# A change to a kernel

A Trainium2 kernel in raw Bass. Each change is traced through the code before it is run; then its result is given, and at the end why.

## The inputs

From the reference program:

~~~python
kernel_name = 'mk_gnn_ffn_d1_gnn_r8_4ca9d3'
~~~

The reference program's inputs, by name, type and shape:

~~~text
x: float32 [6250, 256]
src: int32 [206250]
dst: int32 [206250]
edge_type_16: int32 [206250]
L0_gnn_Wf: float32 [16, 256, 256]
L0_gnn_Wb: float32 [16, 256, 256]
L0_gnn_loop_weight: float32 [256, 256]
L0_gnn_forward_bias: float32 [256]
L0_gnn_backward_bias: float32 [256]
L0_gnn_self_bias: float32 [256]
L0_ffn_attention_mask: float32 [8, 1, 1, 512]
L0_ffn_wr: float32 [256, 1]
L0_ffn_br: float32 [1]
L0_ffn_w1: float32 [256, 1024]
L0_ffn_b1: float32 [1024]
L0_ffn_w2: float32 [1024, 256]
L0_ffn_b2: float32 [256]
~~~

## The kernel

This version passes the check below. Parts that the changes do not touch are left out, as marked.

~~~python
from contextlib import ExitStack
import numpy as np
import concourse.bass as bass
from concourse import mybir
F32 = mybir.dt.float32
BF16 = mybir.dt.bfloat16
I32 = mybir.dt.int32
ALU = mybir.AluOpType
ACT = mybir.ActivationFunctionType
AX = mybir.AxisListType
P = 128
TOP = 0x40000000
ROW_BITS = 17
LANE_BITS = 11
LANE = 1 << LANE_BITS
TILES = 34
HALF = TILES // 2
HIST = 336
EPS = 1e-5
def bits_as_float(v):
    return float(np.array([v], np.uint32).view(np.float32)[0])
def gnn_ffn_kernel(nc, x, src, dst, etype, wf, wb, loop_w, fwd_bias, bwd_bias, self_bias,
                   wr, br, w1, b1, w2, b2, table_f, table_b, x_self, out):
    N, D = x.shape
    E = src.shape[0]
    R = wf.shape[0]
    H = w1.shape[1]
    NB = -(-N // P)
    LAST = N - (NB - 1) * P
    KC = D // P
    HC = H // P
    PAD_ROW = N * R
    EP = 125
    EC = E // EP
    PADS = P - 1
    PASSES = NB
    KEYS = 107 * 16
    K_TOP = max(1, N // 2) - 1
    assert EP * EC == E and EC + PADS <= LANE and N <= 1 << 13 and D == 256
    assert NB % 7 == 0 and NB % 4 == 1
    assert PASSES * TILES * P >= E + NB * PADS and KEYS >= (PASSES + 1) * TILES
    SENTINEL = TOP | (NB << 24) | PAD_ROW
    PB = R * D // 512
    PARTS = 21
    ROW_STAGES = LANE_BITS * (LANE_BITS + 1) // 2 + 1
    ROW_PASSES = 10
    MERGE_PASSES = 4
    SPLIT = ROW_PASSES + 7 * MERGE_PASSES
    RING = 22
    SELF_AT = 6
    TURN_AT = PB - 2
    CHUNK = 7
    EARLY = 4
    NORMS = 2 * CHUNK
    assert (EARLY - 1) * NORMS + CHUNK == NB
    WAYS = 15
    with ExitStack() as ctx:
        def sb(name, shape, dt=F32):
            return ctx.enter_context(nc.sbuf_tensor(name, shape, dt))
        def pb(name, shape, dt=F32):
            return ctx.enter_context(nc.psum_tensor(name, shape, dt))
        def sem(name):
            return ctx.enter_context(nc.semaphore(name))
        h_mem = sb("h_mem", [P, NB * D])
        h = h_mem[:, :].rearrange("p (b d) -> p b d", d=D)
        acc_mem = sb("acc_mem", [P, NB * (D + 1)])
        acc = acc_mem[:, :].rearrange("p (b c) -> p b c", c=D + 1)
        skeys = acc_mem[:, 0:2 * LANE].rearrange("p (a f) -> p a f", a=2)
        skeys_i = skeys.bitcast(I32)
        HELD_AT = NB - 3 * LANE // D
# ... lines 71 to 73 left out
        work_i = [w.bitcast(I32) for w in work]
        typ_i = acc_mem[:, 4 * LANE:4 * LANE + EC].bitcast(I32)
        xt2 = acc_mem[:, 0:NB * KC * P].rearrange("p (b c n) -> p b c n", b=NB, c=KC)
        w_mem = sb("w_mem", [P, KC * R * D])
# ... lines 78 to 86 left out
        hid = oh_mem[:, 0:HC * 512].rearrange("p (c n) -> p c n", c=HC)
        stage = sb("stage", [P, 2, R * D // 2])
        keys = sb("keys", [P, PASSES * TILES + KEYS], I32)
        ends_i = [keys[:, a * EC:(a + 1) * EC] for a in range(2)]
        loop_sb = sb("loop_sb", [P, KC, D])
        ident = sb("ident", [P, P])
        iota_f = sb("iota_f", [P, P])
        xh = sb("xh", [P, 2, D])
        xts = sb("xts", [P, 2, KC, P])
        bias_bc = sb("bias_bc", [P, 4, D])
        first_at = [4 * LANE + EC]
        def first(size):
            first_at[0] += size
            return acc_mem[:, first_at[0] - size:first_at[0]]
        iota_i = first(P).bitcast(I32)
        one = first(1)
        blkmask = first(P)
        sel_hi = first(64)
        sel_lo = first(64)
        hist_s = first(P)
        hist_c = first(64)
        pad_i = first(P).bitcast(I32)
        sgn3 = sb("sgn3", [P, 3, 8])
        small_i = sb("small_i", [P, 16], I32)
        sgn = sb("sgn", [P, 8])
        sgn2 = sb("sgn2", [P, 8])
        padn = sb("padn", [P, 4])
        stats = stage[:, 1, 0:NB * 6].rearrange("p (b c) -> p b c", c=6)
        mv = sb("mv", [P, NB, 2])
        mneg = sb("mneg", [P, NB])
        rstd = sb("rstd", [P, NB])
        lt = sb("lt", [P, NB])
        rows_i = sb("rows_i", [P, 2, HALF + 3], I32)
        loc_i = sb("loc_i", [P, 2, HALF + 3], I32)
        loc_f = sb("loc_f", [P, 2, HALF + 3])
        pad_f = sb("pad_f", [P, 2, HALF + 3])
        blk_i = sb("blk_i", [1, 2, HALF + 3], I32)
        late_at = [0]
        def late(*shape):
            size = int(np.prod(shape))
            at = g_mem[:, late_at[0]:late_at[0] + size]
            late_at[0] += size
            return at if len(shape) == 1 else at.rearrange("p (a b) -> p a b", a=shape[0])
        inv = sb("inv", [P, NB])
        has = sb("has", [P, 2, NB])
        wts = late(NB)
        key_i = late(2, NB).bitcast(I32)
        key_f = late(2, NB)
        cmp_f = stage[:, 0, 0:WAYS * NB].rearrange("p (w b) -> p w b", w=WAYS)
        cnt_f = late(2, WAYS)
        steps_f = late(WAYS + 1)
        thr = sb("thr", [P, 4])
        tie = late(4, NB)
        wr_sb = sb("wr_sb", [P, KC])
        b1_sb = sb("b1_sb", [P, HC])
        br_sb = sb("br_sb", [P, 1])
        wsel = late(NB)
        y_kept = w_mem[:, KC * H + HC * D:KC * H + HC * D + EARLY * 4 * D].rearrange("p (b d) -> p b d", d=D)
        ybuf = late(8, D)
        tri = late(P)
        ones = late(P)
        bank = [pb(f"bank{n}", [P, 512]) for n in range(8)]
        ring = bank[0:4]
        pj = bank[4:6]
        ps_t = bank[6]
        ps_s = bank[7]
        names = ("x_in edges_in bias_in wf_in wb_in loop_in ffn_in const_ready dve_chain stats_ready "
                 "hot_ready hist_chunk hist_masked hist_sum hist_picked hist_total "
                 "keys_out keys_copied sorted_ready held_free stage_done xh_part xh_ready turned xt_ready "
                 "proj_done proj_out half_ready hot_parts onehots_ready mm_done added self_done h_ready "
                 "ring_out ring_in restored wt_done wt_ready cmp_ready cnt_done y_out loop_chain fin_steps folded zeroed hid_done hid_ready "
                 "y_done fin_ready gather_go blocks_go pool_const xt2_ready wt_mask").split()
        S = {n: sem(n) for n in names}
        stored = [sem("stored_lo"), sem("stored_hi")]
        stage_free = [sem("stage_free_lo"), sem("stage_free_hi")]
        gathered = [sem(f"gathered{n}") for n in range(HALF)]
        out_done = [sem("out_done0"), sem("out_done1")]
        block = ctx.enter_context(nc.Block())
        @block.sync
        def _(sp):
            for a in range(2):
                sp.sem_inc(stage_free[a], 1)
            sp.sem_inc(S["ring_in"], 16)
            sp.wait_ge(S["const_ready"], 1)
            sp.dma_start(h[:, 0:NB - 1, :], x[0:(NB - 1) * P, :].rearrange("(b p) d -> p b d", p=P)).then_inc(S["x_in"], 16)
            sp.dma_start(h[0:LAST, NB - 1, :], x[(NB - 1) * P:N, :]).then_inc(S["x_in"], 16)
            sp.dma_start(ends_i[0][0:EP, :], dst.rearrange("(p c) -> p c", c=EC)).then_inc(S["edges_in"], 16)
            sp.dma_start(ends_i[1][0:EP, :], src.rearrange("(p c) -> p c", c=EC)).then_inc(S["edges_in"], 16)
            for c in range(KC):
                sp.dma_start(wrel[:, c], wf[:, c * P:(c + 1) * P, :].rearrange("r p o -> p r o")).then_inc(S["wf_in"], 16)
            sp.dma_start(typ_i[0:EP, :], etype.rearrange("(p c) -> p c", c=EC)).then_inc(S["edges_in"], 16)
            for c in range(KC):
                sp.dma_start(loop_sb[:, c], loop_w[c * P:(c + 1) * P, :]).then_inc(S["loop_in"], 16)
                sp.dma_start(wr_sb[:, c:c + 1], wr[c * P:(c + 1) * P, :]).then_inc(S["bias_in"], 16)
            for n, b in enumerate((fwd_bias, bwd_bias, self_bias, b2)):
                sp.dma_start(bias_bc[:, n, :], b.rearrange("(a d) -> a d", a=1).broadcast_to([P, D])).then_inc(S["bias_in"], 16)
            sp.dma_start(b1_sb[:, :], b1.rearrange("(c p) -> p c", p=P), allow_slow_non_contiguous=True).then_inc(S["bias_in"], 16)
            sp.dma_start(br_sb[:, :], br.rearrange("(a d) -> a d", a=1).broadcast_to([P, 1])).then_inc(S["bias_in"], 16)
            def turn_ring(i, slot, following):
                at = h[:, RING + slot, :]
                sp.wait_ge(S["h_ready"], 2 * i + 3)
                sp.dma_start(x_self[bass.ds(i * P, P), :], at).then_inc(S["ring_out"], 16)
                if following:
                    sp.wait_ge(S["ring_out"], (i - RING + 1) * 16)
                    sp.dma_start(at, x[bass.ds((i + 2) * P, P), :]).then_inc(S["ring_in"], 16)
            def restore(start, stop):
                sp.dma_start(h[:, start:stop, :], x_self[start * P:stop * P, :].rearrange("(b p) d -> p b d", p=P)).then_inc(S["restored"], 16)
            def store_block(table, i, n, between=None):
                t = table.rearrange("(b p r) d -> b p (r d)", p=P, r=R)
                for a in range(2):
                    sp.wait_ge(S["proj_out"], n * PB + (a + 1) * (PB // 2) + 2)
                    sp.dma_start(t[bass.ds(i, 1), :, a * (R * D // 2):(a + 1) * (R * D // 2)].rearrange("a p f -> (a p) f"),
                                 stage[:, a, :]).then_inc(stored[a], 16)
                    sp.wait_ge(stored[a], (n + 1) * 16)
                    sp.sem_inc(stage_free[a], 1)
                    if a == 0 and between is not None:
                        between()
# ... lines 204 to 206 left out
            for c in range(KC):
                sp.dma_start(wrel[:, c], wb[:, c * P:(c + 1) * P, :].rearrange("r p o -> p r o")).then_inc(S["wb_in"], 16)
            with sp.Fori(0, RING) as i:
                store_block(table_b, i, i + NB)
# ... lines 211 to 213 left out
            sp.wait_ge(S["held_free"], 1)
            sp.dma_start(h[:, SPLIT + 2:NB - 1, :], x[(SPLIT + 2) * P:(NB - 1) * P, :].rearrange("(b p) d -> p b d", p=P)).then_inc(S["x_in"], 16)
            sp.dma_start(h[0:LAST, NB - 1, :], x[(NB - 1) * P:N, :]).then_inc(S["x_in"], 16)
            restore(RING + 2, SPLIT)
            for a in range(2):
# ... lines 219 to 224 left out
            sp.wait_ge(S["proj_done"], 2 * NB * PB)
            sp.dma_start(w1_sb, w1.rearrange("(c p) m -> p c m", p=P)).then_inc(S["ffn_in"], 16)
            sp.dma_start(w2_sb, w2.rearrange("(c p) o -> p c o", p=P)).then_inc(S["ffn_in"], 16)
            with sp.Fori(0, (NB - 1) // 2) as i:
                for a in range(2):
                    sp.wait_ge(S["fin_ready"], 2 * i + a + 2)
                    sp.dma_start(out[bass.ds(i * 2 * P + a * P, P), :], h[:, bass.ds(2 * i + a, 1), :].rearrange("p a d -> p (a d)")).then_inc(out_done[a], 16)
            sp.wait_ge(S["fin_ready"], NB + 1)
            sp.dma_start(out[(NB - 1) * P:N, :], h[0:LAST, NB - 1, :]).then_inc(out_done[0], 16)
            sp.wait_ge(out_done[0], ((NB - 1) // 2 + 1) * 16)
            sp.wait_ge(out_done[1], ((NB - 1) // 2) * 16)
        @block.gpsimd
        def _(pool):
            g = nc.gpsimd
            g.memset(h[:, NB - 1, :], 0.0).then_inc(S["const_ready"], 1)
            g.iota(iota_i[:, :], pattern=[[1, P]], base=0, channel_multiplier=0).then_inc(S["pool_const"], 1)
            g.iota(small_i[:, 0:8], pattern=[[0, 8]], base=0, channel_multiplier=1).then_inc(S["pool_const"], 1)
# ... lines 242 to 247 left out
            for hot in (hot_hi, hot_lo):
                for a in range(2):
                    g.memset(hot[:, a, HIST - 6:HIST, :], 0.0).then_inc(S["pool_const"], 1)
            pool.wait_ge(S["hist_chunk"], 2 * (EC // (HIST - 6)))
            g.memset(grow[:, :, D:D + 1], 1.0).then_inc(S["pool_const"], 1)
            def gather(table, i):
                for t in range(TILES):
                    half, s = t // HALF, t % HALF
                    pool.wait_ge(S["mm_done"], TILES * i + t + 1)
                    if s == 0:
                        pool.wait_ge(S["half_ready"], 2 * i + half + 1)
                    pool.sem_inc(S["gather_go"], 1)
                    g.indirect_dma_start(grow[:, s, 0:D], None, table,
                                         bass.IndirectOffsetOnAxis(rows_i[:, half, s:s + 1], 0)).then_inc(gathered[s], 16)
# ... lines 262 to 276 left out
        def _(act):
            a_ = nc.scalar
            act.sem_inc(S["proj_out"], 2)
            act.sem_inc(S["xt_ready"], 1)
            act.sem_inc(S["xt2_ready"], 1)
            act.sem_inc(S["y_out"], 4)
            act.wait_ge(S["stats_ready"], 1)
            def norm_block(i, n, at=None):
                act.wait_ge(S["turned"], n + 1)
                a_.activation(xh[:, 0, :], h[:, bass.ds(i if at is None else at, 1), :].rearrange("p a d -> p (a d)"), ACT.Identity,
                              bias=mneg[:, bass.ds(i, 1)]).then_inc(S["xh_part"], 1)
                act.wait_ge(S["xh_part"], n + 1)
                a_.activation(xh[:, 1, :], xh[:, 0, :], ACT.Copy, scale=rstd[:, bass.ds(i, 1)]).then_inc(S["xh_ready"], 1)
            def copy_turned(n, odd):
                act.wait_ge(S["turned"], n + 2)
                a_.activation(xts[:, odd, :, :].rearrange("p c n -> p (c n)"), ps_t[:, odd * KC * P:(odd + 1) * KC * P],
                              ACT.Copy).then_inc(S["xt_ready"], 1)
            def one_hots(i, half):
                act.wait_ge(S["half_ready"], 2 * i + half + 1)
                for s in range(HALF):
                    a_.activation(onehot[:, half, s, :], iota_f[:, :], ACT.Abs, bias=loc_f[:, half, s:s + 1]).then_inc(S["hot_parts"], 1)
                act.wait_ge(S["hot_parts"], (2 * i + half + 1) * HALF)
                both = onehot[:, half, :, :].rearrange("p s n -> p (s n)")
                a_.activation(both, both, ACT.Relu, scale=-1.0, bias=1.0).then_inc(S["onehots_ready"], 1)
            def project_out(n, following, odd, i=None, at=None):
                if following is not None:
                    norm_block(following, n + 1, at)
                for k in range(PB):
                    half, at = k // (PB // 2), k % (PB // 2) * 512
                    if k == TURN_AT and following is not None:
                        copy_turned(n + 1, 1 - odd)
                    act.wait_ge(S["proj_done"], n * PB + k + 1)
                    if at == 0:
                        act.wait_ge(stage_free[half], n + 1)
                    a_.activation(stage[:, half, at:at + 512], pj[k % 2][:, :], ACT.Copy).then_inc(S["proj_out"], 1)
                    if i is not None and k == 4:
                        one_hots(i + 1, 0)
                if i is not None:
                    one_hots(i + 1, 1)
            def project_pairs(start, stop, base):
                with act.Fori(start // 2, stop // 2) as j:
                    for a in range(2):
                        project_out(2 * j + a + base, 2 * j + a + 1, (a + base) % 2, 2 * j + a if base else None)
            norm_block(0, 0)
            copy_turned(0, 0)
            project_pairs(0, NB - 1, 0)
            project_out(NB - 1, 0, (NB - 1) % 2)
            for half in range(2):
                one_hots(0, half)
            project_pairs(0, RING, NB)
            def project_ring(i, a):
                act.wait_ge(S["ring_in"], (i + 1 - RING) * 16)
                project_out(i + NB, i + 1, (a + NB) % 2, i, RING + 1 - a)
            with act.Fori(RING // 2, SPLIT // 2) as j:
                for a in range(2):
                    project_ring(2 * j + a, a)
            project_ring(SPLIT, 0)
            act.wait_ge(S["x_in"], 64)
            project_out(SPLIT + 1 + NB, SPLIT + 2, (1 + NB) % 2, SPLIT + 1)
            project_pairs(SPLIT + 2, NB - 1, NB)
            project_out(2 * NB - 1, None, (2 * NB - 1) % 2, NB - 1)
            with act.Fori(0, NB // CHUNK) as c:
                act.wait_ge(S["folded"], c + 1)
                a_.activation(acc[:, bass.ds(c * CHUNK, CHUNK), :].rearrange("p b c -> p (b c)"),
                              iota_f[:, 0:1].broadcast_to([P, CHUNK * (D + 1)]), ACT.Copy).then_inc(S["zeroed"], 1)
            with act.Fori(PASSES, 2 * PASSES - 1) as i:
                for half in range(2):
                    one_hots(i + 1, half)
            def copy_late(i, odd):
                copy_turned(i + 2 * NB, odd)
                a_.activation(xt2[:, bass.ds(i, 1)].rearrange("p a c n -> p (a c n)"), ps_t[:, odd * KC * P:(odd + 1) * KC * P],
                              ACT.Copy).then_inc(S["xt2_ready"], 1)
            def hidden(g, width, between=None):
                for m in range(HC):
                    act.wait_ge(S["hid_done"], g * HC + m + 1)
                    a_.activation(hid[:, m, 0:width], bank[m % 2][:, 0:width], ACT.Gelu_apprx_tanh,
                                  bias=b1_sb[:, m:m + 1]).then_inc(S["hid_ready"], 1)
                    if between is not None:
                        between(m)
            def keep(g, between=None):
                for q in range(4):
                    if between is not None:
                        between(2 * q)
                    act.wait_ge(S["y_done"], 4 * g + q + 1)
                    a_.activation(y_kept[:, bass.ds(4 * g + q, 1), :].rearrange("p a d -> p (a d)"), bank[2 + q][:, 0:D],
                                  ACT.Copy).then_inc(S["y_out"], 1)
                    if between is not None:
                        between(2 * q + 1)
            act.wait_ge(S["stats_ready"], 2)
            norm_block(0, 2 * NB)
            for i in range(CHUNK):
                if i + 1 < CHUNK:
                    norm_block(i + 1, i + 1 + 2 * NB)
                copy_late(i, i % 2)
            act.wait_ge(S["ffn_in"], 32)
            with act.Fori(0, EARLY - 1) as g:
                def norm_next(n):
                    i = CHUNK + NORMS * g + n
                    if 0 < n <= NORMS:
                        copy_late(i - 1, (CHUNK + n - 1) % 2)
                    if n < NORMS:
                        if n % CHUNK == 0:
                            act.wait_ge(S["stats_ready"], 2 * g + n // CHUNK + 3)
                        norm_block(i, i + 2 * NB)
                hidden(g, 4 * P, norm_next)
                keep(g, lambda k: norm_next(HC + k))
            hidden(EARLY - 1, 4 * P)
            keep(EARLY - 1)
            with act.Fori(EARLY, NB // 4) as g:
                act.wait_ge(S["y_done"], 4 * g)
                hidden(g, 4 * P)
            act.wait_ge(S["y_done"], NB - 1)
            hidden(NB // 4, P)
        @block.vector
        def _(dve):
            v = nc.vector
            links = [0]
            for name in ("h_ready", "fin_ready"):
                dve.sem_inc(S[name], 1)
            def link(*ins):
                for x_ in ins:
                    links[0] += 1
                    x_.then_inc(S["dve_chain"], 1)
                dve.wait_ge(S["dve_chain"], links[0])
            dve.wait_ge(S["pool_const"], 10)
            link(v.memset(skeys[:, :, :], bits_as_float(SENTINEL)),
                 v.tensor_copy(iota_f[:, :], iota_i[:, :]))
            def statistics(b):
                return v.bn_stats(stats[:, b, :], h[:, b, :])
            local = [0]
            def step(*ins):
                for x_ in ins:
                    local[0] += 1
                    x_.then_inc(S["loop_chain"], 1)
                dve.wait_ge(S["loop_chain"], local[0])
            def end_steps():
                local[0] = 0
                dve.sem_clear(S["loop_chain"])
            def finish_statistics(mean, var, neg, inv_std, t):
                step(v.tensor_scalar(neg, mean, -1.0, None, ALU.mult),
                     v.tensor_scalar(var, var, 1.0, EPS, ALU.mult, ALU.add))
                step(v.tensor_scalar(t.bitcast(I32), var.bitcast(I32), 1, None, ALU.logical_shift_right))
                step(v.tensor_scalar(inv_std.bitcast(I32), t.bitcast(I32), -1.0, float(0x5F3759DF), ALU.mult, ALU.add))
                for _ in range(3):
                    step(v.tensor_tensor(t, inv_std, inv_std, ALU.mult))
                    step(v.tensor_tensor(t, t, var, ALU.mult))
                    step(v.tensor_scalar(t, t, -0.5, 1.5, ALU.mult, ALU.add))
                    step(v.tensor_tensor(inv_std, inv_std, t, ALU.mult))
            dve.wait_ge(S["x_in"], 32)
            link(*[statistics(b) for b in range(NB)])
            link(*[v.bn_aggr(mv[:, b, :], stats[:, b, :]) for b in range(NB)])
            link(v.tensor_copy(inv[:, :], mv[:, :, 1]))
            finish_statistics(mv[:, :, 0], inv[:, :], mneg[:, :], rstd[:, :], lt[:, :])
            end_steps()
            v.tensor_copy(padn[:, 3:4], iota_f[:, 0:1]).then_inc(S["stats_ready"], 1)
            link(*[v.tensor_scalar(small_i[:, 8 + b:9 + b], small_i[:, b:b + 1], b, 1,
                                   ALU.logical_shift_right, ALU.bitwise_and) for b in range(7)])
            link(v.tensor_scalar(sgn[:, 0:7], small_i[:, 8:15], -2.0, 1.0, ALU.mult, ALU.add))
            link(v.tensor_tensor(sgn2[:, 1:7], sgn[:, 0:6], sgn[:, 1:7], ALU.mult))
            link(v.tensor_scalar(hist_s[:, :].bitcast(I32), iota_i[:, :], 3, None, ALU.logical_shift_right),
                 v.tensor_scalar(small_i[:, 8:9], small_i[:, 0:1], 3, None, ALU.logical_shift_right),
                 v.tensor_scalar(small_i[:, 9:10], small_i[:, 0:1], 7, None, ALU.bitwise_and),
                 v.tensor_scalar(hist_c[:, :].bitcast(I32), iota_i[:, 0:64], 7, None, ALU.bitwise_and))
            link(v.tensor_copy(padn[:, 0:2], small_i[:, 8:10]),
                 v.tensor_copy(iota_f[:, :], hist_s[:, :].bitcast(I32)),
                 v.tensor_copy(sel_lo, hist_c[:, :].bitcast(I32)))
            link(v.tensor_scalar(blkmask, iota_f[:, :], padn[:, 0:1], None, ALU.is_equal),
                 v.tensor_scalar(sel_hi, iota_f[:, 0:64], padn[:, 1:2], None, ALU.is_equal),
                 v.tensor_scalar(sel_lo, sel_lo, padn[:, 1:2], None, ALU.is_equal))
            link(v.tensor_copy(iota_f[:, :], iota_i[:, :]))
            dve.wait_ge(S["edges_in"], 48)
            W = HIST - 6
            for d in range(2):
                node = ends_i[d][0:EP, :]
                link(v.tensor_scalar(work_i[0][0:EP, 0:EC], node, 10, None, ALU.logical_shift_right),
                     v.tensor_scalar(work_i[1][0:EP, 0:EC], node, 7, 7, ALU.logical_shift_right, ALU.bitwise_and))
                for c in range(EC // W):
                    n = d * (EC // W) + c
                    if n >= 2:
                        dve.wait_ge(S["hist_chunk"], n - 1)
                    for digit, hot in ((0, hot_hi), (1, hot_lo)):
                        v.tensor_tensor(hot[0:EP, n % 2, 0:W, :],
                                        work_i[digit][0:EP, c * W:(c + 1) * W].unsqueeze(2).broadcast_to([EP, W, 8]),
                                        iota_f[0:EP, 0:8].unsqueeze(1).broadcast_to([EP, W, 8]),
                                        ALU.is_equal).then_inc(S["hot_ready"], 1)
                dve.wait_ge(S["hot_ready"], 2 * (d + 1) * (EC // W))
            for d in range(2):
                dve.wait_ge(S["hist_chunk"], 2 * (EC // W))
                v.tensor_tensor(hist_s[:, :], bank[d][:, 0:P], blkmask, ALU.mult).then_inc(S["hist_masked"], 1)
                dve.wait_ge(S["hist_sum"], d + 1)
                v.tensor_tensor(hist_c[:, :], bank[2][:, 0:64], sel_lo, ALU.mult).then_inc(S["hist_picked"], 1)
                dve.wait_ge(S["hist_total"], d + 1)
                link(v.tensor_scalar(small_i[0:64, 8:9], bank[3][0:64, 0:1], -1.0, None, ALU.mult))
                link(v.tensor_scalar(small_i[0:64, 9:10], small_i[0:64, 8:9], P - 1, None, ALU.bitwise_and))
                link(v.tensor_copy(padn[0:64, 0:1], small_i[0:64, 9:10]))
                link(v.tensor_scalar(small_i[0:64, 10:11], small_i[0:64, 0:1], 24, TOP, ALU.logical_shift_left, ALU.bitwise_or))
                link(v.tensor_tensor(hist_s[0:64, :].bitcast(I32), pad_i[0:64, :],
                                     small_i[0:64, 10:11].broadcast_to([64, P]), ALU.bitwise_or),
                     v.tensor_scalar(work[0][0:64, 0:P], iota_f[0:64, :], padn[0:64, 0:1], None, ALU.is_lt))
                link(v.copy_predicated(skeys[0:NB, d, EC:EC + PADS], work_i[0][0:NB, 0:PADS],
                                       hist_s[0:NB, 0:PADS]))
                link(v.tensor_scalar(work_i[0][0:EP, 0:EC], ends_i[d][0:EP, :], ROW_BITS, TOP,
                                     ALU.logical_shift_left, ALU.bitwise_or),
                     v.tensor_scalar(work_i[1][0:EP, 0:EC], ends_i[1 - d][0:EP, :], 4, None, ALU.logical_shift_left))
                link(v.tensor_tensor(work_i[0][0:EP, 0:EC], work_i[0][0:EP, 0:EC], work_i[1][0:EP, 0:EC], ALU.bitwise_or))
                link(v.tensor_tensor(skeys_i[0:EP, d, 0:EC], work_i[0][0:EP, 0:EC], typ_i[0:EP, :], ALU.bitwise_or))
            link(v.memset(sgn3[:, :, :], 1.0))
            link(v.tensor_copy(sgn3[:, 0, 0:5], sgn2[:, 1:6]),
# ... lines 485 to 490 left out
            def other():
                nonlocal flips
                flips += 1
                return bufs[flips % 2]
            def put(ins):
                nonlocal count
                count += 1
                ins.then_inc(done, 1)
            def ready():
                if count:
                    dve.wait_ge(done, count)
            def directed_half(m, k, r, to):
                a, b = (y.rearrange("p (g r h t l) -> p g r h t l", r=2, h=1 << (m - 1 - k), t=2, l=1 << k)
                        for y in (cur, to))
                put(v.tensor_tensor(b[:, :, r, :, r, :], a[:, :, r, :, 0, :], a[:, :, r, :, 1, :], ALU.min))
                put(v.tensor_tensor(b[:, :, r, :, 1 - r, :], a[:, :, r, :, 0, :], a[:, :, r, :, 1, :], ALU.max))
            def ascend_half(k, which, to):
                a, b = (y.rearrange("p (h t l) -> p h t l", t=2, l=1 << k) for y in (cur, to))
                put(v.tensor_tensor(b[:, :, which, :], a[:, :, 0, :], a[:, :, 1, :], (ALU.min, ALU.max)[which]))
            def ascend(k, to=None):
                nonlocal cur
                ready()
                to = other() if to is None else to
                for which in range(2):
                    ascend_half(k, which, to)
                cur = to
            def negate(sign):
                nonlocal cur
                ready()
                to = other()
                put(v.tensor_scalar(to, cur, sign, None, ALU.mult))
                cur = to
            def turn():
                nonlocal cur
                ready()
                to = other()
                put(v.transpose(to, cur))
                cur = to
            def quadrants(bit):
                nonlocal cur
                ready()
                to = other()
                for q in range(4):
                    w = q ^ bit
                    put(v.tensor_scalar(to[32 * q:32 * q + 32], cur[32 * w:32 * w + 32], -1.0, None, ALU.mult))
                ready()
                put(v.tensor_tensor(to, cur, to, ALU.min))
                cur = to
# ... lines 539 to 541 left out
            def row_half(n, lanes):
# ... lines 543 to 560 left out
                if half == 1:
                    cur = to
                    if final:
                        ready()
                        dve.sem_clear(done)
            def only_from(c, least, step):
                nonlocal cur, count, flips
                ready()
                was = cur, count, flips
                with dve.If(c >= least):
                    step()
                now = cur, count, flips
                with dve.Else():
                    if now[2] % 2 != was[2] % 2:
                        v.tensor_copy(now[0], was[0]).then_inc(done, now[1] - was[1])
                    else:
                        dve.sem_inc(done, now[1] - was[1])
# ... lines 578 to 612 left out
            def copy_keys(d, q, source):
                dve.wait_ge(S["keys_out"], 4 * d + q + 1)
                to = keys[:, d * PASSES * TILES:d * PASSES * TILES + KEYS].rearrange("p (r c) -> p c r", c=16)
                v.tensor_copy(to[:, 4 * q:4 * q + 4, :],
                              source[:, :].bitcast(I32).rearrange("p (c r) -> p c r", c=4)[:, :, 0:KEYS // 16]).then_inc(S["keys_copied"], 1)
# ... lines 618 to 638 left out
            def load_blocks(i, half):
                dve.wait_ge(S["half_ready"], 2 * i + half + 1)
                dve.sem_inc(S["blocks_go"], 1)
                _, blocks = nc.values_load_multi_w_load_instructions(
                    blk_i[0:1, half, 0:HALF], engines=(mybir.EngineType.DVE,), min_val=0, max_val=NB - 1,
                    skip_runtime_bounds_check_because="the block is masked to six bits and clamped to the last one")
                return blocks
            def add_tile(i, t, blk):
                dve.wait_ge(S["mm_done"], TILES * i + t + HALF + 1)
                dve.wait_ge(S["added"], TILES * i + t + 4)
                to = acc[:, bass.ds(blk, 1), :].rearrange("p a c -> p (a c)")
                v.tensor_tensor(to, ring[t % 4][:, 0:D + 1], to, ALU.add).then_inc(S["added"], 1)
            def self_loop(i, at):
                hb = h[:, bass.ds(at, 1), :].rearrange("p a d -> p (a d)")
                dve.wait_ge(S["self_done"], i + 1)
                v.scalar_tensor_tensor(out=hb, in0=ps_s[:, 0:D], scalar=2.0, in1=hb, op0=ALU.mult, op1=ALU.add).then_inc(S["h_ready"], 1)
                dve.wait_ge(S["h_ready"], 2 * i + 2)
                v.tensor_tensor(hb, hb, bias_bc[:, 2, :], ALU.add).then_inc(S["h_ready"], 1)
            def add_tiles(i, between=None, at=None):
                for half in range(2):
                    blocks = load_blocks(i, half)
                    for s in range(HALF):
                        t = half * HALF + s
                        add_tile(i, t, blocks[s])
                        if between is not None:
                            between(t)
                        if t == SELF_AT and at is not None:
                            self_loop(i, at)
                    stage_half(i + 1, half, 10 * (i + 1) + 5 * half)
            dve.wait_ge(S["bias_in"], (KC + 6) * 16)
            bufs = [held[:, 1, :], held[:, 2, :]]
            for i in range(ROW_PASSES):
                def sort_rows(t):
                    n = i * 14 + t // 2
                    if t % 2 == 1 and t < 28 and n < 2 * ROW_STAGES:
                        row_half(n, held[:, 0, :])
                add_tiles(i, sort_rows, i)
            def merge_passes(start, stop, ringed):
                with dve.Fori(start, stop) as c:
                    for a in range(MERGE_PASSES):
                        def merge(t):
                            n = 11 * a + t // 3
                            if t % 3 == 1 and n < 2 * PARTS:
                                merge_half(c, n // 2, n % 2, held[:, 0, :])
                        i = ROW_PASSES + MERGE_PASSES * c + a
                        add_tiles(i, merge, RING + a % 2 if ringed else i)
            merge_passes(0, (RING - ROW_PASSES) // MERGE_PASSES, False)
            merge_passes((RING - ROW_PASSES) // MERGE_PASSES, 7, True)
# ... lines 687 to 695 left out
            def fold_scales(d):
                dve.wait_ge(S["added"], (d + 1) * PASSES * TILES + 4)
                dve.wait_ge(S["h_ready"], 2 * NB + 1)
                link(v.tensor_scalar(inv[:, :], acc[:, :, D], 1.0, None, ALU.max),
                     v.tensor_scalar(has[:, d, :], acc[:, :, D], 1.0, None, ALU.min))
                link(v.reciprocal(inv[:, :], inv[:, :]))
                link(v.tensor_tensor(inv[:, :], inv[:, :], has[:, d, :], ALU.mult))
            def fold_sums(c):
                rows = [h[:, bass.ds(c * CHUNK + b, 1), :].rearrange("p a d -> p (a d)") for b in range(CHUNK)]
                step(*[v.scalar_tensor_tensor(
                    out=rows[b], in0=acc[:, bass.ds(c * CHUNK + b, 1), 0:D].rearrange("p a d -> p (a d)"),
                    scalar=inv[:, bass.ds(c * CHUNK + b, 1)], in1=rows[b], op0=ALU.mult, op1=ALU.add) for b in range(CHUNK)])
                return rows
            def fold_bias(d, i):
                hb = h[:, bass.ds(i, 1), :].rearrange("p a d -> p (a d)")
                return v.scalar_tensor_tensor(out=hb, in0=bias_bc[:, d, :], scalar=has[:, d, bass.ds(i, 1)], in1=hb,
                                              op0=ALU.mult, op1=ALU.add)
            dve.wait_ge(S["restored"], 3 * 16)
            fold_scales(0)
            with dve.Fori(0, NB // CHUNK) as c:
                fold_sums(c)
                end_steps()
                v.tensor_copy(padn[:, 3:4], iota_f[:, 0:1]).then_inc(S["folded"], 1)
            dve.wait_ge(S["zeroed"], NB // CHUNK)
            with dve.Fori(PASSES, 2 * PASSES) as i:
                def bias_on_the_way(t):
                    if t == SELF_AT:
                        fold_bias(0, i - PASSES).then_inc(S["h_ready"], 1)
                add_tiles(i, bias_on_the_way)
            dve.wait_ge(S["h_ready"], 3 * NB + 1)
            fold_scales(1)
            with dve.Fori(0, NB // CHUNK) as c:
                rows = fold_sums(c)
                step(*[fold_bias(1, c * CHUNK + b) for b in range(CHUNK)])
                step(*[v.bn_stats(stats[:, b, :], rows[b]) for b in range(CHUNK)])
                step(*[v.bn_aggr(mv[:, b, :], stats[:, b, :]) for b in range(CHUNK)])
                step(v.tensor_copy(lt[:, 0:CHUNK], mv[:, 0:CHUNK, 1]))
                finish_statistics(mv[:, 0:CHUNK, 0], lt[:, 0:CHUNK], mneg[:, bass.ds(c * CHUNK, CHUNK)],
                                  rstd[:, bass.ds(c * CHUNK, CHUNK)], lt[:, CHUNK:2 * CHUNK])
                end_steps()
                v.tensor_copy(padn[:, 3:4], iota_f[:, 0:1]).then_inc(S["stats_ready"], 1)
            dve.wait_ge(S["wt_done"], NB)
            link(v.tensor_scalar(wts[:, :], ps_s[:, 0:NB], br_sb[:, 0:1], None, ALU.add))
            link(v.tensor_scalar(wts[:, :], wts[:, :], 0.0, None, ALU.add))
            wt_i = wts[:, :].bitcast(I32)
            link(v.tensor_scalar(key_i[:, 0, :], wt_i, 31, None, ALU.arith_shift_right))
            link(v.tensor_scalar(key_i[:, 0, :], key_i[:, 0, :], -(1 << 31), None, ALU.bitwise_or))
            link(v.tensor_tensor(key_i[:, 0, :], key_i[:, 0, :], wt_i, ALU.bitwise_xor))
            link(v.tensor_scalar(key_i[:, 1, :], key_i[:, 0, :], 0xFFFF, None, ALU.bitwise_and))
            link(v.tensor_scalar(key_i[:, 0, :], key_i[:, 0, :], 16, 0xFFFF, ALU.logical_shift_right, ALU.bitwise_and))
            link(v.tensor_copy(key_f[:, :, :], key_i[:, :, :]))
            link(v.tensor_scalar(key_f[:, 0, NB - 1:NB], key_f[:, 0, NB - 1:NB], 1.0, None, ALU.add))
            link(v.tensor_scalar(thr[:, 2:3], small_i[:, 0:1], float(LAST), None, ALU.is_lt))
            link(v.tensor_scalar(key_f[:, 0, NB - 1:NB], key_f[:, 0, NB - 1:NB], thr[:, 2:3], -1.0, ALU.mult, ALU.add))
            link(v.tensor_scalar(steps_f[:, 0:WAYS], iota_f[:, 1:WAYS + 1], 1.0, None, ALU.mult))
            rounds = 0
            for phase in range(2):
# ... lines 753 to 759 left out
                link(v.memset(thr[:, 0:1], 0.0))
                for step in (4096.0, 256.0, 16.0, 1.0):
                    link(v.tensor_scalar(cnt_f[:, 0, :], steps_f[:, 0:WAYS], step, thr[:, 0:1], ALU.mult, ALU.add))
                    link(v.tensor_tensor(cmp_f, key_f[:, 0, :].unsqueeze(1).broadcast_to([P, WAYS, NB]),
                                         cnt_f[:, 0, :].unsqueeze(2).broadcast_to([P, WAYS, NB]), ALU.is_ge))
                    v.tensor_reduce(cnt_f[:, 1, :], cmp_f, AX.X, ALU.add).then_inc(S["wt_ready"], 1)
                    rounds += 1
                    dve.wait_ge(S["cnt_done"], rounds)
                    link(v.tensor_scalar(cnt_f[:, 1, :], ps_t[:, 0:WAYS], float(K_TOP), step, ALU.is_ge, ALU.mult))
                    link(v.tensor_reduce(thr[:, 1:2], cnt_f[:, 1, :], AX.X, ALU.add))
                    link(v.tensor_tensor(thr[:, 0:1], thr[:, 0:1], thr[:, 1:2], ALU.add))
# ... lines 771 to 785 left out
            def finish_blocks(g, seconds):
                n = len(seconds)
                rows = [h[:, bass.ds(4 * g + q, 1), :].rearrange("p a d -> p (a d)") for q in range(n)]
                for q in range(n):
                    v.tensor_scalar(ybuf[:, q, :], rows[q], mneg[:, bass.ds(4 * g + q, 1)], rstd[:, bass.ds(4 * g + q, 1)],
                                    ALU.add, ALU.mult).then_inc(S["fin_steps"], 1)
                dve.wait_ge(S["fin_steps"], 12 * g + n)
                for q in range(n):
                    v.tensor_tensor(rows[q], rows[q], ybuf[:, q, :], ALU.add).then_inc(S["fin_steps"], 1)
                for q in range(n):
                    dve.wait_ge(S["y_done"], 4 * g + q + 1)
                    v.tensor_tensor(ybuf[:, 4 + q, :], seconds[q], bias_bc[:, 3, :], ALU.add).then_inc(S["fin_steps"], 1)
                dve.wait_ge(S["fin_steps"], 12 * g + 3 * n)
                for q in range(n):
                    v.scalar_tensor_tensor(out=rows[q], in0=ybuf[:, 4 + q, :], scalar=wsel[:, bass.ds(4 * g + q, 1)],
                                           in1=rows[q], op0=ALU.mult, op1=ALU.add).then_inc(S["fin_ready"], 1)
                dve.wait_ge(S["fin_ready"], 4 * g + n + 1)
            dve.wait_ge(S["y_out"], 4 * EARLY + 4)
# ... lines 804 to 809 left out
        def _(pe):
# ... lines 811 to 813 left out
            def count_chunk(n):
                d, c, W = n // 5, n % 5, HIST // 16
                pe.wait_ge(S["hot_ready"], 2 * n + 2)
                for k in range(W):
                    last = te.matmul(bank[d][:, 0:P], hot_hi[0:EP, n % 2, 16 * k:16 * k + 16, :].rearrange("p c v -> p (c v)"),
                                     hot_lo[0:EP, n % 2, 16 * k:16 * k + 16, :].rearrange("p c v -> p (c v)"),
                                     start=c == 0 and k == 0, stop=c == 4 and k == W - 1)
                last.then_inc(S["hist_chunk"], 1)
            def pick_counts(n):
                d = n // 2
                if n % 2 == 0:
                    pe.wait_ge(S["hist_masked"], d + 1)
                    te.matmul(bank[2][:, 0:64], hist_s[:, :], sel_hi, start=True, stop=True).then_inc(S["hist_sum"], 1)
                else:
                    pe.wait_ge(S["hist_picked"], d + 1)
                    te.matmul(bank[3][0:64, 0:1], hist_c[:, :], one, start=True, stop=True).then_inc(S["hist_total"], 1)
            def turn_block(n, odd):
                pe.wait_ge(S["xh_ready"], n + 1)
                for c in range(KC):
                    at = (odd * KC + c) * P
                    last = te.transpose(ps_t[:, at:at + P], xh[:, 1, c * P:(c + 1) * P], ident[:, :])
                last.then_inc(S["turned"], 1)
            def project_bank(n, k, odd):
                pe.wait_ge(S["proj_out"], PB * n + k + 1)
                for c in range(KC):
                    last = te.matmul(pj[k % 2][:, :], xts[:, odd, c, :], wrel[:, c, 2 * k:2 * k + 2, :].rearrange("p r o -> p (r o)"),
                                     start=c == 0, stop=c == KC - 1)
                last.then_inc(S["proj_done"], 1)
            def project(n, odd, between=None):
                pe.wait_ge(S["xt_ready"], n + 2)
                for k in range(PB):
                    if k == TURN_AT:
                        turn_block(n + 1, 1 - odd)
                    project_bank(n, k, odd)
                    if between is not None:
                        between(k)
            pe.wait_ge(S["pool_const"], 10)
            turn_block(0, 0)
            pe.wait_ge(S["wf_in"], KC * 16)
            for i in range(6):
                def count_between(k):
                    if i < 5 and k % 4 == 3:
                        count_chunk(2 * i + k // 4)
                    if i == 5 and k % 2 == 1:
                        pick_counts(k // 2)
# ... lines 859 to 863 left out
            def turn_keys(d, lanes, q, to):
                for c in range(4):
                    at = (4 * q + c) * P
                    last = te.transpose(to[:, c * P:(c + 1) * P], lanes[:, at:at + P], ident[:, :])
                last.then_inc(S["keys_out"], 1)
# ... lines 869 to 871 left out
            def sum_tile(i, t):
                half, s = t // HALF, t % HALF
                if s == 0:
                    pe.wait_ge(S["onehots_ready"], 2 * i + half + 1)
                pe.wait_ge(S["added"], TILES * i + t + (3 if t < 2 else 1))
                pe.wait_ge(gathered[s], 32 * i + 16 * half + 16)
                te.matmul(ring[t % 4][:, 0:D + 1], onehot[:, half, s, :], grow[:, s, :], start=True, stop=True).then_inc(S["mm_done"], 1)
            pe.wait_ge(S["wb_in"], KC * 16)
            pe.wait_ge(S["loop_in"], KC * 16)
            def forward_pass(i, odd, turn_next):
                n = i + NB
# ... lines 883 to 912 left out
            def router(i, odd):
                pe.wait_ge(S["xt2_ready"], i + 2)
                for k in range(KC):
                    last = te.matmul(ps_s[:, bass.ds(i, 1)], xts[:, odd, k, :], wr_sb[:, k:k + 1],
                                     start=k == 0, stop=k == KC - 1)
                last.then_inc(S["wt_done"], 1)
            def turn_late(i, odd):
                pe.wait_ge(S["xt2_ready"], i + 1)
                turn_block(i + 2 * NB, odd)
            def count_round(n):
                if n == 0:
                    pe.wait_ge(S["pool_const"], 13)
                pe.wait_ge(S["wt_ready"], n + 1)
                if n < 8:
                    te.matmul(ps_t[:, 0:WAYS], ones[:, :], cnt_f[:, 1, :], start=True, stop=True).then_inc(S["cnt_done"], 1)
                else:
                    te.matmul(ps_t[:, 0:2 * NB], ones[:, :], tie[:, 0:2, :].rearrange("p a b -> p (a b)"), start=True, stop=True)
                    te.matmul(ps_t[:, 2 * NB:3 * NB], tri[:, :], tie[:, 1, :], start=True, stop=True).then_inc(S["cnt_done"], 1)
# ... lines 931 to 955 left out
            for i in range(CHUNK + 1):
                if i < CHUNK:
                    turn_late(i, i % 2)
                if i > 0:
                    router(i - 1, (i - 1) % 2)
            pe.wait_ge(S["ffn_in"], 32)
            with pe.Fori(0, EARLY - 1) as g:
                def norm_next(n):
                    i = CHUNK + NORMS * g + n
                    if 1 < n <= NORMS + 1:
                        router(i - 2, (CHUNK + n) % 2)
                    if 0 < n <= NORMS:
                        turn_late(i - 1, (CHUNK + n - 1) % 2)
# ... lines 969 to 975 left out
INS = {"x": "x", "src": "src", "dst": "dst", "etype": "edge_type_16", "wf": "L0_gnn_Wf", "wb": "L0_gnn_Wb",
# ... lines 977 to 979 left out
def kernel(**inputs):
# ... lines 981 to 984 left out
    for name, given in INS.items():
        a = np.ascontiguousarray(inputs[given])
        arrays[f"in_{name}"] = a
        args[name] = nc.dram_tensor(f"in_{name}", a.shape, mybir.dt.from_np(a.dtype), kind="ExternalInput").ap()
    n, d = inputs["x"].shape
    rels = inputs["L0_gnn_Wf"].shape[0]
    rows = -(-n // P) * P * rels
    for name in ("table_f", "table_b"):
        args[name] = nc.dram_tensor(name, (rows, d), F32).ap()
    args["x_self"] = nc.dram_tensor("x_self", (-(-n // P) * P, d), F32).ap()
    args["out"] = nc.dram_tensor("out_0", (n, d), F32, kind="ExternalOutput").ap()
# ... lines 996 to 999 left out
~~~

## The check

Each version is built for the chip and then run in the instruction-level simulator with its race detector on. The run must end, and the outputs must be finite and agree with the reference within bounds. A version can fail by a data race, a semaphore race, a deadlock, NaN or inf, wrong values, a read of memory that it has not written, or a refusal by the build. The simulator fills memory that was never written with NaN and refuses most reads of bytes that still belong to an earlier tile.

## Change 1, to the kernel above

~~~diff
--- before.py
+++ after.py
@@ -49,6 +49,7 @@
     RING = 22
     SELF_AT = 6
     TURN_AT = PB - 2
+    AHEAD = 14
     CHUNK = 7
     EARLY = 4
     NORMS = 2 * CHUNK
@@ -106,12 +107,13 @@
         hist_s = first(P)
         hist_c = first(64)
         pad_i = first(P).bitcast(I32)
+        stats = first(NB * 6).rearrange("p (b c) -> p b c", c=6)
         sgn3 = sb("sgn3", [P, 3, 8])
         small_i = sb("small_i", [P, 16], I32)
         sgn = sb("sgn", [P, 8])
         sgn2 = sb("sgn2", [P, 8])
         padn = sb("padn", [P, 4])
-        stats = stage[:, 1, 0:NB * 6].rearrange("p (b c) -> p b c", c=6)
+        stats2 = stage[:, 1, 0:CHUNK * 6].rearrange("p (b c) -> p b c", c=6)
         mv = sb("mv", [P, NB, 2])
         mneg = sb("mneg", [P, NB])
         rstd = sb("rstd", [P, NB])
@@ -167,14 +169,15 @@
             for a in range(2):
                 sp.sem_inc(stage_free[a], 1)
             sp.sem_inc(S["ring_in"], 16)
-            sp.wait_ge(S["const_ready"], 1)
-            sp.dma_start(h[:, 0:NB - 1, :], x[0:(NB - 1) * P, :].rearrange("(b p) d -> p b d", p=P)).then_inc(S["x_in"], 16)
-            sp.dma_start(h[0:LAST, NB - 1, :], x[(NB - 1) * P:N, :]).then_inc(S["x_in"], 16)
+            sp.dma_start(h[:, 0:AHEAD, :], x[0:AHEAD * P, :].rearrange("(b p) d -> p b d", p=P)).then_inc(S["x_in"], 16)
             sp.dma_start(ends_i[0][0:EP, :], dst.rearrange("(p c) -> p c", c=EC)).then_inc(S["edges_in"], 16)
-            sp.dma_start(ends_i[1][0:EP, :], src.rearrange("(p c) -> p c", c=EC)).then_inc(S["edges_in"], 16)
             for c in range(KC):
                 sp.dma_start(wrel[:, c], wf[:, c * P:(c + 1) * P, :].rearrange("r p o -> p r o")).then_inc(S["wf_in"], 16)
+            sp.dma_start(ends_i[1][0:EP, :], src.rearrange("(p c) -> p c", c=EC)).then_inc(S["edges_in"], 16)
             sp.dma_start(typ_i[0:EP, :], etype.rearrange("(p c) -> p c", c=EC)).then_inc(S["edges_in"], 16)
+            sp.dma_start(h[:, AHEAD:NB - 1, :], x[AHEAD * P:(NB - 1) * P, :].rearrange("(b p) d -> p b d", p=P)).then_inc(S["x_in"], 16)
+            sp.wait_ge(S["const_ready"], 1)
+            sp.dma_start(h[0:LAST, NB - 1, :], x[(NB - 1) * P:N, :]).then_inc(S["x_in"], 16)
             for c in range(KC):
                 sp.dma_start(loop_sb[:, c], loop_w[c * P:(c + 1) * P, :]).then_inc(S["loop_in"], 16)
                 sp.dma_start(wr_sb[:, c:c + 1], wr[c * P:(c + 1) * P, :]).then_inc(S["bias_in"], 16)
@@ -319,7 +322,9 @@
                         project_out(2 * j + a + base, 2 * j + a + 1, (a + base) % 2, 2 * j + a if base else None)
             norm_block(0, 0)
             copy_turned(0, 0)
-            project_pairs(0, NB - 1, 0)
+            project_pairs(0, AHEAD - 2, 0)
+            act.wait_ge(S["stats_ready"], 2)
+            project_pairs(AHEAD - 2, NB - 1, 0)
             project_out(NB - 1, 0, (NB - 1) % 2)
             for half in range(2):
                 one_hots(0, half)
@@ -331,7 +336,7 @@
                 for a in range(2):
                     project_ring(2 * j + a, a)
             project_ring(SPLIT, 0)
-            act.wait_ge(S["x_in"], 64)
+            act.wait_ge(S["x_in"], 80)
             project_out(SPLIT + 1 + NB, SPLIT + 2, (1 + NB) % 2, SPLIT + 1)
             project_pairs(SPLIT + 2, NB - 1, NB)
             project_out(2 * NB - 1, None, (2 * NB - 1) % 2, NB - 1)
@@ -362,7 +367,7 @@
                                   ACT.Copy).then_inc(S["y_out"], 1)
                     if between is not None:
                         between(2 * q + 1)
-            act.wait_ge(S["stats_ready"], 2)
+            act.wait_ge(S["stats_ready"], 3)
             norm_block(0, 2 * NB)
             for i in range(CHUNK):
                 if i + 1 < CHUNK:
@@ -376,7 +381,7 @@
                         copy_late(i - 1, (CHUNK + n - 1) % 2)
                     if n < NORMS:
                         if n % CHUNK == 0:
-                            act.wait_ge(S["stats_ready"], 2 * g + n // CHUNK + 3)
+                            act.wait_ge(S["stats_ready"], 2 * g + n // CHUNK + 4)
                         norm_block(i, i + 2 * NB)
                 hidden(g, 4 * P, norm_next)
                 keep(g, lambda k: norm_next(HC + k))
@@ -422,13 +427,16 @@
                     step(v.tensor_tensor(t, t, var, ALU.mult))
                     step(v.tensor_scalar(t, t, -0.5, 1.5, ALU.mult, ALU.add))
                     step(v.tensor_tensor(inv_std, inv_std, t, ALU.mult))
-            dve.wait_ge(S["x_in"], 32)
-            link(*[statistics(b) for b in range(NB)])
-            link(*[v.bn_aggr(mv[:, b, :], stats[:, b, :]) for b in range(NB)])
-            link(v.tensor_copy(inv[:, :], mv[:, :, 1]))
-            finish_statistics(mv[:, :, 0], inv[:, :], mneg[:, :], rstd[:, :], lt[:, :])
-            end_steps()
-            v.tensor_copy(padn[:, 3:4], iota_f[:, 0:1]).then_inc(S["stats_ready"], 1)
+            def first_statistics(start, stop):
+                link(*[statistics(b) for b in range(start, stop)])
+                link(*[v.bn_aggr(mv[:, b, :], stats[:, b, :]) for b in range(start, stop)])
+                link(v.tensor_copy(inv[:, start:stop], mv[:, start:stop, 1]))
+                finish_statistics(mv[:, start:stop, 0], inv[:, start:stop], mneg[:, start:stop], rstd[:, start:stop],
+                                  lt[:, start:stop])
+                end_steps()
+                v.tensor_copy(padn[:, 3:4], iota_f[:, 0:1]).then_inc(S["stats_ready"], 1)
+            dve.wait_ge(S["x_in"], 16)
+            first_statistics(0, AHEAD)
             link(*[v.tensor_scalar(small_i[:, 8 + b:9 + b], small_i[:, b:b + 1], b, 1,
                                    ALU.logical_shift_right, ALU.bitwise_and) for b in range(7)])
             link(v.tensor_scalar(sgn[:, 0:7], small_i[:, 8:15], -2.0, 1.0, ALU.mult, ALU.add))
@@ -444,9 +452,9 @@
                  v.tensor_scalar(sel_hi, iota_f[:, 0:64], padn[:, 1:2], None, ALU.is_equal),
                  v.tensor_scalar(sel_lo, sel_lo, padn[:, 1:2], None, ALU.is_equal))
             link(v.tensor_copy(iota_f[:, :], iota_i[:, :]))
-            dve.wait_ge(S["edges_in"], 48)
             W = HIST - 6
             for d in range(2):
+                dve.wait_ge(S["edges_in"], 16 if d == 0 else 48)
                 node = ends_i[d][0:EP, :]
                 link(v.tensor_scalar(work_i[0][0:EP, 0:EC], node, 10, None, ALU.logical_shift_right),
                      v.tensor_scalar(work_i[1][0:EP, 0:EC], node, 7, 7, ALU.logical_shift_right, ALU.bitwise_and))
@@ -460,6 +468,9 @@
                                         iota_f[0:EP, 0:8].unsqueeze(1).broadcast_to([EP, W, 8]),
                                         ALU.is_equal).then_inc(S["hot_ready"], 1)
                 dve.wait_ge(S["hot_ready"], 2 * (d + 1) * (EC // W))
+                if d == 0:
+                    dve.wait_ge(S["x_in"], 48)
+                    first_statistics(AHEAD, NB)
             for d in range(2):
                 dve.wait_ge(S["hist_chunk"], 2 * (EC // W))
                 v.tensor_tensor(hist_s[:, :], bank[d][:, 0:P], blkmask, ALU.mult).then_inc(S["hist_masked"], 1)
@@ -727,8 +738,8 @@
             with dve.Fori(0, NB // CHUNK) as c:
                 rows = fold_sums(c)
                 step(*[fold_bias(1, c * CHUNK + b) for b in range(CHUNK)])
-                step(*[v.bn_stats(stats[:, b, :], rows[b]) for b in range(CHUNK)])
-                step(*[v.bn_aggr(mv[:, b, :], stats[:, b, :]) for b in range(CHUNK)])
+                step(*[v.bn_stats(stats2[:, b, :], rows[b]) for b in range(CHUNK)])
+                step(*[v.bn_aggr(mv[:, b, :], stats2[:, b, :]) for b in range(CHUNK)])
                 step(v.tensor_copy(lt[:, 0:CHUNK], mv[:, 0:CHUNK, 1]))
                 finish_statistics(mv[:, 0:CHUNK, 0], lt[:, 0:CHUNK], mneg[:, bass.ds(c * CHUNK, CHUNK)],
                                   rstd[:, bass.ds(c * CHUNK, CHUNK)], lt[:, CHUNK:2 * CHUNK])
~~~

### Trace

1. The hunks, in order.
- Constant `AHEAD = 14`.
- `stats` moves from `stage[:, 1]` to `first(NB * 6)` in `acc_mem`. `stats2` is a 7-block view in the old place.
- SP: the x load of blocks 0 to NB-2 becomes two DMAs, 0 to 13 and 14 to NB-2. The `const_ready` wait moves before the tail load. The src load moves after the `wf` loads. Semaphores `x_in`, `edges_in`, `wf_in`.
- ACT: the forward pairs split at block 12 with a `stats_ready` wait of 2. `x_in` 64 becomes 80. The later `stats_ready` waits rise by one.
- DVE: `first_statistics(start, stop)` is called for 0..14 behind `x_in` 16, and for 14..NB behind `x_in` 48, between the two histogram directions.
- DVE: `edges_in` is waited at 16 for d = 0 and 48 for d = 1.
- DVE: the late statistics use `stats2`.

2. Sizes. `(EARLY - 1) * NORMS + CHUNK == NB` gives 3 * 14 + 7 = 49, so NB = 49. `acc_mem` holds 49 * 257 = 12593 words per partition. `count_chunk` has five chunks per direction, and DVE's chunk width is W = `HIST - 6` = 330, so EC is at least 1650; `EC + PADS <= LANE` caps it at 1921. `first_at` starts at 8192 + EC, at most 10113. The earlier pieces take 128 + 1 + 128 + 64 + 64 + 128 + 64 + 128 = 705, then 294 more, ending at most at 11112. That is below 12593. No new SBUF is allocated.

3. Does anything else use the new `stats` bytes while they live? `skeys` is words 0 to 4095, and `typ_i` ends where `first` begins. The printed pieces of `first` are disjoint by the running counter. `xt2` and `acc` overlay the range, but `copy_late` runs behind the late `stats_ready` waits, and accumulation belongs to the table passes, after both first statistics. The placement of `work` is left out; its histogram use is on DVE, and each producer is closed by `link`. `bn_stats` writes each row before `bn_aggr` reads it, with a `link` between. No collision appears in the printed lines.

4. `stats2` has 42 words in `stage[:, 1]`, for b = 0 to 6. It is written by `bn_stats` and read by `bn_aggr` in the same loop trip with `step` between. Its range is inside the old `stats` range, so it asks for no new bytes.

5. Does the split of ACT read statistics too early? `project_pairs(0, 12, 0)` ends with n = 11 and `following` = 12, so `norm_block` reads h, `mneg` and `rstd` of block 12 at most. The first call covers 0 to 13. After `act.wait_ge(S["stats_ready"], 2)` the range 12 to 47 normalises blocks 13 to 48, which both calls cover. The boundary closes.

6. Later `stats_ready` values. Increments: two first ones and seven from the `NB // CHUNK` loop, nine in all. The late norm waits 3, which is the first chunk. In the `EARLY` loop, g = 0 waits 4 and 5, g = 1 waits 6 and 7, g = 2 waits 8 and 9. Each names the right chunk and the last equals the total.

7. Can the middle statistics deadlock? ACT stops after block 11 until DVE has finished d = 0. For d = 0 DVE needs `hist_chunk` up to 3 (n = 4 waits 3). PE does chunks 0 and 1 in block 0 and 2 and 3 in block 1, all before block 12. The `x_in` 48 wait needs the tail DMA, which needs only Pool's memset of `h[:, NB - 1, :]`, Pool's first instruction. No cycle is formed.

8. `iota_f` is altered between the two statistics calls, but `link(v.tensor_copy(iota_f[:, :], iota_i[:, :]))` restores it first. `local` returns to 0 and `loop_chain` is cleared after its final `step` wait on the same engine, so the second call begins from zero. These two close.

9. The `x_in` total: three first loads give 48, and two reloads behind `held_free` give 96 - 16 = 80. ACT's wait of 80 is therefore the full count. Block NB-1 is memset by Pool before its DMA, through `const_ready`; the two earlier x DMAs do not touch block NB-1, so moving that wait is harmless.

10. Now the partial wait: `dve.wait_ge(S["x_in"], 16)`. Which DMAs can have incremented by then? SP issues `h[:, 0:AHEAD, :]` with `.then_inc(S["x_in"], 16)`, then dst, two `wf` loads, src, etype, then `h[:, AHEAD:NB - 1, :]` with the same increment. Between the two x DMAs SP has no wait of any kind. The `const_ready` wait stands after the second, and guards only the third. None of these three x loads depends on DVE having passed its wait.

11. Does the shared queue order them? The Trainium skill's page on DMA: Bandwidth & Descriptors says a DMA's 16 is made of separate increments from engines that finish independently, that completion is not FIFO per issuing engine, and that two in-flight DMAs sharing a semaphore let a wait for the first pass before it has landed. Here, for example, 12 increments of the first x DMA and 4 of the second make 16. DVE would then run `statistics(b)` on blocks 0 to 13 with part of the first transfer outstanding. The size of the transfers between makes this less likely in time but supplies no order.

12. The same for `edges_in`. `dve.wait_ge(S["edges_in"], 16 if d == 0 else 48)` means dst for d = 0, yet src and etype add to the same semaphore with no SP wait after dst. So 16 can be made up from dst and src, and `node = ends_i[0]` can be read early. Before the change the wait was 48 of 48, and `x_in` was 32 of the 32 then issuable; both were full totals, which no mixture can meet early. The d = 1 wait of 48 and the `x_in` wait of 48 remain full totals and stay sound.

13. Is the ambiguity removed by something between? DVE reaches the `x_in` wait after `pool_const` 10 and a `link`, neither of which follows the first x DMA's completion. For `edges_in` the intervening DVE work follows only the same ambiguous `x_in` wait. Nothing closes either question.

14. Weighing. Capacity, counts, view lifetimes and progress all hold. Two waits, `x_in` 16 first and `edges_in` 16 next, can be satisfied by increments of different unordered DMAs, on the structure of the program rather than on a lucky schedule. The unordered read of `h` is the consequence; the wait itself is the first thing met. The forecast is a semaphore race at `x_in`. The remaining chance of passing rests on the checker accepting same-queue DMAs as ordered, which the skill does not support.

Verdict before the run: it fails with a semaphore race (chance of passing: 14 in 100).

### Result

The version failed with a semaphore race.

~~~text
SemaphoreRace: DVE (I-2794) waits for semaphore $100 x_in >= 16, which can be met by SP (I-55) (incremented it to 16) and also by SP (I-63) (incremented it to 48): on hardware the wait may pass after either.
~~~

## Trying a fix

Steps 10 and 11 found it: DVE's `x_in >= 16`, met by SP I-55 (to 16) or I-63 (to 48). Step 12 found the same slip at `edges_in`. The first x load and dst each need their own semaphore; the other `x_in` and `edges_in` totals drop by 16.

~~~diff
--- before.py
+++ after.py
@@ -153,5 +153,5 @@
         ps_t = bank[6]
         ps_s = bank[7]
-        names = ("x_in edges_in bias_in wf_in wb_in loop_in ffn_in const_ready dve_chain stats_ready "
+        names = ("x_head_in x_in dst_in edges_in bias_in wf_in wb_in loop_in ffn_in const_ready dve_chain stats_ready "
                  "hot_ready hist_chunk hist_masked hist_sum hist_picked hist_total "
                  "keys_out keys_copied sorted_ready held_free stage_done xh_part xh_ready turned xt_ready "
@@ -170,6 +170,6 @@
                 sp.sem_inc(stage_free[a], 1)
             sp.sem_inc(S["ring_in"], 16)
-            sp.dma_start(h[:, 0:AHEAD, :], x[0:AHEAD * P, :].rearrange("(b p) d -> p b d", p=P)).then_inc(S["x_in"], 16)
-            sp.dma_start(ends_i[0][0:EP, :], dst.rearrange("(p c) -> p c", c=EC)).then_inc(S["edges_in"], 16)
+            sp.dma_start(h[:, 0:AHEAD, :], x[0:AHEAD * P, :].rearrange("(b p) d -> p b d", p=P)).then_inc(S["x_head_in"], 16)
+            sp.dma_start(ends_i[0][0:EP, :], dst.rearrange("(p c) -> p c", c=EC)).then_inc(S["dst_in"], 16)
             for c in range(KC):
                 sp.dma_start(wrel[:, c], wf[:, c * P:(c + 1) * P, :].rearrange("r p o -> p r o")).then_inc(S["wf_in"], 16)
@@ -337,5 +337,5 @@
                     project_ring(2 * j + a, a)
             project_ring(SPLIT, 0)
-            act.wait_ge(S["x_in"], 80)
+            act.wait_ge(S["x_in"], 64)
             project_out(SPLIT + 1 + NB, SPLIT + 2, (1 + NB) % 2, SPLIT + 1)
             project_pairs(SPLIT + 2, NB - 1, NB)
@@ -436,5 +436,5 @@
                 end_steps()
                 v.tensor_copy(padn[:, 3:4], iota_f[:, 0:1]).then_inc(S["stats_ready"], 1)
-            dve.wait_ge(S["x_in"], 16)
+            dve.wait_ge(S["x_head_in"], 16)
             first_statistics(0, AHEAD)
             link(*[v.tensor_scalar(small_i[:, 8 + b:9 + b], small_i[:, b:b + 1], b, 1,
@@ -455,5 +455,5 @@
             W = HIST - 6
             for d in range(2):
-                dve.wait_ge(S["edges_in"], 16 if d == 0 else 48)
+                dve.wait_ge(*((S["dst_in"], 16) if d == 0 else (S["edges_in"], 32)))
                 node = ends_i[d][0:EP, :]
                 link(v.tensor_scalar(work_i[0][0:EP, 0:EC], node, 10, None, ALU.logical_shift_right),
@@ -470,5 +470,5 @@
                 dve.wait_ge(S["hot_ready"], 2 * (d + 1) * (EC // W))
                 if d == 0:
-                    dve.wait_ge(S["x_in"], 48)
+                    dve.wait_ge(S["x_in"], 32)
                     first_statistics(AHEAD, NB)
             for d in range(2):
~~~

Each early wait now counts one DMA alone. `x_in` gets 32 from the two remaining first loads and 64 after both reloads; `edges_in` gets 32 from src and etype. Two more semaphores should fit. The risks are a left-out wait on `x_in` or `edges_in` that keeps the old total, and a left-out user of the `acc_mem` words that now hold `stats`. Neither is indicated by the printed lines, so a pass is likely. Chance of passing: 81 in 100.

The patched version passed the check.

The pass confirms that the split waits hold in the simulator; the patched version was not run on a chip. The patch cures the fault. The first statistics still wait only for blocks 0 to 13, and the first histogram only for `dst`, so no overlap is given up; the price is two semaphores. The `edges_in` hunks had no run of their own. The forecast's worry over left-out waits and users of `acc_mem` was a guess, and no failure bore it out.

## Why change 1 failed

The message and the Trainium skill's page DMA: Bandwidth & Descriptors show the fault. The rule is that a wait must not be reachable by increments it does not count, unless these are ordered after the wait or after the increments it does count.

The base kernel waited for 32, the full total of its two initial loads, and the reloads stood behind `held_free`. Change 1 waits for 16 while three loads add 48 to `x_in`, and nothing orders the increments of the second and third loads after DVE's wait or after the landing of the first load.

A chip could be harmed: that page reports stale reads seen when two in-flight DMAs shared a semaphore.

The trace in hindsight. Steps 10 and 11 decided it, and they hold.

Step 9 is false in its sum: "two reloads behind `held_free` give 96 - 16 = 80". The reloads give 32, and 48 + 32 = 80; its total stands.

The message's partner reached 48 and is likely the tail, while step 11 exemplified the second load. Both belong to the same fault.

Step 12's second fault, `edges_in` at 16, never showed in a run, because the run of the failing version reported `x_in` and the patched version has both mended.

Step 3 rested on the unseen placement of `work`, and step 7 on the partly unseen PE loop. The patched version keeps that layout and ACT split, which settles both for the simulator.

To carry over. When a wait is lowered to a part of a semaphore's total so that a consumer can start early, check every other DMA that adds to that semaphore. Its increments must be ordered after the consumer's wait or after the increments that the wait counts. Where they are ordered after neither, a wait for a partial total identifies no particular DMA.
